# Re-timing of Vector-engine side work (link counts, radial turns, basis) into the message step, with link counting moved behind it

A Trainium2 kernel in Tile, reviewed for correctness before it was run.

## The reference

~~~python
import numpy as np
import jax
import jax.numpy as jnp
def _softmax(x, axis=-1):
    return jax.nn.softmax(x, axis=axis)
def _gelu(x):
    return jax.nn.gelu(x, approximate=True)
def _silu(x):
    return jax.nn.silu(x)
def _sigmoid(x):
    return jax.nn.sigmoid(x)
def _layernorm(x, axis=-1, eps=1e-05):
    m = jnp.mean(x, axis=axis, keepdims=True)
    v = jnp.var(x, axis=axis, keepdims=True)
    return (x - m) / jnp.sqrt(v + eps)
def _scatter_add(tgt, idx, src, axis=0):
    return tgt.at[idx].add(src)
def _segment_sum(src, seg, n):
    return jax.ops.segment_sum(src, seg, n)
kernel_name = 'mk_gnn_resnorm_d1_gnn_r8_2b60a8'
def setup_inputs(seed: int=0):
    np.random.seed(seed)
    _w = jnp.asarray
    def _rec_inputs():
        import jax
        import jax.numpy as jnp
        _gk = jax.random.key(seed)
        x = -8.776e-05 + 1 * jax.random.normal(jax.random.fold_in(_gk, 1), (1250, 512), jnp.float32)
        src = jax.random.randint(jax.random.fold_in(_gk, 2), (40000,), 0, 1250, jnp.int32)
        dst = jax.random.randint(jax.random.fold_in(_gk, 3), (40000,), 0, 1250, jnp.int32)
        _o = jnp.argsort(dst, stable=True)
        src = src[_o]
        dst = dst[_o]
        edge_attr_3 = -0.000369394 + 0.57735 * jax.random.normal(jax.random.fold_in(_gk, 11), (40000, 3), jnp.float32)
        edge_weight = jax.random.uniform(jax.random.fold_in(_gk, 13), (40000,), jnp.float32, 0.0, 1.39999)
        return (x, src, dst, edge_attr_3, edge_weight)
    x, src, dst, edge_attr_3, edge_weight = _rec_inputs()
    def _L0_gnn_setup():
        import jax, jax.numpy as jnp
        import numpy as np
        N_NODES = 1250
        N_EDGES = 20000
        R_CUT = 1.4415
        N_RBF = 20
        def silu(x):
            return x * jax.nn.sigmoid(x)
        def _painn_block(x, edge_index, edge_attr1, edge_attr2, W1, b1, W2, b2, W3, b3, U, V, Wu1, bu1, Wu2, bu2):
            src, dst = (edge_index[0], edge_index[1])
            E = src.shape[0]
            x_j = x[src]
            v_j = x_j[:, :384].reshape(E, 128, 3)
            s_j = x_j[:, 384:]
            s_j = silu(s_j @ W1 + b1) @ W3 + b3
            r = edge_attr2[:, None]
            n = jnp.arange(1, N_RBF + 1, dtype=x.dtype)
            rbf = jnp.sqrt(2.0 / R_CUT) * jnp.sin(n * jnp.pi * r / R_CUT) / r
            cutoff = 0.5 * (jnp.cos(jnp.pi * r / R_CUT) + 1.0) * (r < R_CUT)
            edge_basis = rbf * cutoff @ W2 + b2
            split = s_j * edge_basis
            s1, s2, s3 = (split[:, :128], split[:, 128:256], split[:, 256:])
            v_msg = v_j * s1[:, :, None] + s3[:, :, None] * edge_attr1[:, None, :]
            msg = jnp.concatenate([v_msg.reshape(E, 384), s2], axis=1)
            x = x + jax.ops.segment_sum(msg, dst, num_segments=N_NODES)
            x_j = x[src]
            v = x_j[:, :384].reshape(E, 3, 128)
            v = v @ U
            v_V = v @ V
            v = v.reshape(E, 128, 3)
            v_V = v_V.reshape(E, 128, 3)
            norm = jnp.linalg.norm(v_V, axis=2)
            s = x_j[:, 384:]
            h = silu(jnp.concatenate([norm, s], axis=1) @ Wu1 + bu1) @ Wu2 + bu2
            s1, s2, s3 = (h[:, :128], h[:, 128:256], h[:, 256:])
            v = v * s1[:, :, None]
            dot = jnp.einsum('ijk,ijk->ij', v, v_V)
            scal = dot + s3
            msg = jnp.concatenate([v.reshape(E, 384), scal], axis=1)
            x = x + jax.ops.segment_sum(msg, dst, num_segments=N_NODES)
            return x
        key = jax.random.key(seed)
        ks = jax.random.split(key, 12)
        x = jax.random.normal(ks[0], (N_NODES, 512), jnp.float32)
        edge_index = jax.random.randint(ks[1], (2, N_EDGES), 0, N_NODES, dtype=jnp.int64)
        ea1 = jax.random.normal(ks[2], (N_EDGES, 3), jnp.float32)
        edge_attr1 = ea1 / jnp.linalg.norm(ea1, axis=1, keepdims=True)
        edge_attr2 = jax.random.uniform(ks[3], (N_EDGES,), jnp.float32) * 1.3 + 0.1
        def lin(k, fi, fo):
            return (jax.random.normal(k, (fi, fo), jnp.float32) / np.sqrt(fi)).astype(jnp.float32)
        return {'x': x, 'edge_index': edge_index, 'edge_attr1': edge_attr1, 'edge_attr2': edge_attr2, 'W1': lin(ks[4], 128, 128), 'b1': jnp.zeros(128, jnp.float32), 'W2': lin(ks[5], 20, 384), 'b2': jnp.zeros(384, jnp.float32), 'W3': lin(ks[6], 128, 384), 'b3': jnp.zeros(384, jnp.float32), 'U': lin(ks[7], 128, 128), 'V': lin(ks[8], 128, 128), 'Wu1': lin(ks[9], 256, 128), 'bu1': jnp.zeros(128, jnp.float32), 'Wu2': lin(ks[10], 128, 384), 'bu2': jnp.zeros(384, jnp.float32)}
    _L0_gnn_all = _L0_gnn_setup()
    _L0_gnn_in = {k: v for k, v in _L0_gnn_all.items() if k in ('W1', 'b1', 'W2', 'b2', 'W3', 'b3', 'U', 'V', 'Wu1', 'bu1', 'Wu2', 'bu2')}
    del _L0_gnn_all
    return {'x': x, 'src': src, 'dst': dst, 'edge_attr_3': edge_attr_3, 'edge_weight': edge_weight, 'L0_gnn_W1': _L0_gnn_in['W1'], 'L0_gnn_b1': _L0_gnn_in['b1'], 'L0_gnn_W2': _L0_gnn_in['W2'], 'L0_gnn_b2': _L0_gnn_in['b2'], 'L0_gnn_W3': _L0_gnn_in['W3'], 'L0_gnn_b3': _L0_gnn_in['b3'], 'L0_gnn_U': _L0_gnn_in['U'], 'L0_gnn_V': _L0_gnn_in['V'], 'L0_gnn_Wu1': _L0_gnn_in['Wu1'], 'L0_gnn_bu1': _L0_gnn_in['bu1'], 'L0_gnn_Wu2': _L0_gnn_in['Wu2'], 'L0_gnn_bu2': _L0_gnn_in['bu2']}
def reference(x, src, dst, edge_attr_3, edge_weight, L0_gnn_W1, L0_gnn_b1, L0_gnn_W2, L0_gnn_b2, L0_gnn_W3, L0_gnn_b3, L0_gnn_U, L0_gnn_V, L0_gnn_Wu1, L0_gnn_bu1, L0_gnn_Wu2, L0_gnn_bu2):
    import jax
    import jax.numpy as jnp
    def _L0_gnn_ref(x, edge_index, edge_attr1, edge_attr2, W1, b1, W2, b2, W3, b3, U, V, Wu1, bu1, Wu2, bu2):
        import jax, jax.numpy as jnp
        import numpy as np
        N_NODES = 1250
        N_EDGES = 20000
        R_CUT = 1.4415
        N_RBF = 20
        def silu(x):
            return x * jax.nn.sigmoid(x)
        def _painn_block(x, edge_index, edge_attr1, edge_attr2, W1, b1, W2, b2, W3, b3, U, V, Wu1, bu1, Wu2, bu2):
            src, dst = (edge_index[0], edge_index[1])
            E = src.shape[0]
            x_j = x[src]
            v_j = x_j[:, :384].reshape(E, 128, 3)
            s_j = x_j[:, 384:]
            s_j = silu(s_j @ W1 + b1) @ W3 + b3
            r = edge_attr2[:, None]
            n = jnp.arange(1, N_RBF + 1, dtype=x.dtype)
            rbf = jnp.sqrt(2.0 / R_CUT) * jnp.sin(n * jnp.pi * r / R_CUT) / r
            cutoff = 0.5 * (jnp.cos(jnp.pi * r / R_CUT) + 1.0) * (r < R_CUT)
            edge_basis = rbf * cutoff @ W2 + b2
            split = s_j * edge_basis
            s1, s2, s3 = (split[:, :128], split[:, 128:256], split[:, 256:])
            v_msg = v_j * s1[:, :, None] + s3[:, :, None] * edge_attr1[:, None, :]
            msg = jnp.concatenate([v_msg.reshape(E, 384), s2], axis=1)
            x = x + jax.ops.segment_sum(msg, dst, num_segments=N_NODES)
            x_j = x[src]
            v = x_j[:, :384].reshape(E, 3, 128)
            v = v @ U
            v_V = v @ V
            v = v.reshape(E, 128, 3)
            v_V = v_V.reshape(E, 128, 3)
            norm = jnp.linalg.norm(v_V, axis=2)
            s = x_j[:, 384:]
            h = silu(jnp.concatenate([norm, s], axis=1) @ Wu1 + bu1) @ Wu2 + bu2
            s1, s2, s3 = (h[:, :128], h[:, 128:256], h[:, 256:])
            v = v * s1[:, :, None]
            dot = jnp.einsum('ijk,ijk->ij', v, v_V)
            scal = dot + s3
            msg = jnp.concatenate([v.reshape(E, 384), scal], axis=1)
            x = x + jax.ops.segment_sum(msg, dst, num_segments=N_NODES)
            return x
        return _painn_block(x, edge_index, edge_attr1, edge_attr2, W1, b1, W2, b2, W3, b3, U, V, Wu1, bu1, Wu2, bu2)
    edge_index = jnp.stack([src, dst])
    x = _layernorm(x + _L0_gnn_ref(x, edge_index, edge_attr_3, edge_weight, L0_gnn_W1, L0_gnn_b1, L0_gnn_W2, L0_gnn_b2, L0_gnn_W3, L0_gnn_b3, L0_gnn_U, L0_gnn_V, L0_gnn_Wu1, L0_gnn_bu1, L0_gnn_Wu2, L0_gnn_bu2), axis=-1)
    return x
_drawn_inputs = setup_inputs
def setup_inputs(seed=0):
    import zlib
    import numpy as np
    out = dict(_drawn_inputs(seed))
    spreads = {'L0_gnn_b1': (0.0, 0.1),
     'L0_gnn_b2': (0.0, 0.347),
     'L0_gnn_b3': (0.0, 0.1),
     'L0_gnn_bu1': (0.0, 2.0),
     'L0_gnn_bu2': (0.0, 2.0)}
    factors = {}
    for name, (base, spread) in spreads.items():
        noise = np.random.default_rng([zlib.crc32(name.encode()), seed]).standard_normal(out[name].shape)
        drawn = base * np.exp(spread * noise) if base else spread * noise
        out[name] = jnp.asarray(drawn.astype(out[name].dtype))
    for name, factor in factors.items():
        out[name] = (out[name] * factor).astype(out[name].dtype)
    return out
~~~

## The kernel before

This version passed the check below.

Parts that the change does not touch are left out, as marked.

~~~python
import itertools
import math
from contextlib import ExitStack
import numpy as np
import concourse.bass as bass
import concourse.tile as tile
from concourse import mybir
from concourse._compat import with_exitstack
F32 = mybir.dt.float32
F16 = mybir.dt.float16
BF16 = mybir.dt.bfloat16
F32R = mybir.dt.float32r
I32 = mybir.dt.int32
AF = mybir.ActivationFunctionType
ALU = mybir.AluOpType
AX = mybir.AxisListType
PSUM = bass.MemoryType.PSUM
P = 128
C = 128
V = 3 * C
R_CUT = 1.4415
N_RBF = 20
EPS = 1e-05
MAGIC = 12582912.0
TWO_PI = float(np.nextafter(np.float32(2.0 * math.pi), np.float32(0.0)))
NORM = 0.5 * math.sqrt(2.0 / R_CUT)
FEAT = 32
BIAS_ROWS = 65
CARRY = 4
CHUNK = 512
TPC = CHUNK // P
CPG = 4
SHARE = 16
MARGIN = 8
WIN = SHARE + 2 * MARGIN
GSPAN = CPG * SHARE
REACH = GSPAN - SHARE + WIN
KEPT = P - 2 * MARGIN
LOW = 256
PARTS = 5
PACK = 4096.0
REC = 8
GROUP = 4
LEAD = 3
LAG = 2
# ... lines 46 to 71 left out
):
# ... lines 73 to 75 left out
    NB = -(-n_nodes // P)
    tail = n_nodes - (NB - 1) * P
    NCH = -(-n_edges // CHUNK)
    NGR = -(-NCH // CPG)
    NCP = NGR * CPG
# ... lines 81 to 86 left out
    const = ctx.enter_context(tc.tile_pool(name="const", bufs=1))
    fields = ctx.enter_context(tc.tile_pool(name="fields", bufs=1))
    sh.counts = fields.tile([P, NB, NGR * GSPAN + REACH - GSPAN], F16, name="counts")
# ... lines 90 to 94 left out
    front = front_scope.enter_context(tc.tile_pool(name="front", bufs=1))
    ps_front = front_scope.enter_context(tc.tile_pool(name="ps_front", bufs=1, space=PSUM))
# ... lines 97 to 100 left out
    def load_edges(t, ap, per=1):
        flat = ap if per == 1 else ap.rearrange("e k -> (e k)")
        n = full * CHUNK * per
        nc.sync.dma_start(t[:full, :], flat[:n].rearrange("(c e) -> c e", e=CHUNK * per))
# ... lines 105 to 108 left out
    def numbers(shape, pattern, base, step, name):
        t = const.tile(shape, F32, name=name)
        nc.gpsimd.iota(
            t, pattern=pattern, base=base, channel_multiplier=step,
            allow_small_or_imprecise_dtypes=True,
        )
        return t
    def load(engine, ap, shape, name):
        t = const.tile(shape, F32, name=name)
        engine.dma_start(t, ap)
        return t
    warm = const.tile([P, 1], F32, name="warm")
    nc.vector.memset(warm, 0.0)
    bias_f = front.tile([BIAS_ROWS - 1 + 32, V + 2 * C], F32, name="bias_f")
    nc.vector.memset(bias_f, 0.0)
    sh.nodes = const.tile([P, NB * width], F32, name="nodes")
# ... lines 125 to 130 left out
    dst_r = front.tile([NCP, CHUNK], I32, name="dst_r")
    nc.gpsimd.memset(dst_r[unfilled:, :], inside)
    diff = front.tile([P, P], I32)
    nc.gpsimd.iota(diff, pattern=[[1, P]], base=0, channel_multiplier=-1)
    part = numbers([P, 1], [[0, 1]], 0, 1, "part")
    nc.gpsimd.memset(sh.src_r[unfilled:, :], 0.0)
    size = CPG * (V + 2 * C)
    sh.more = const.tile([P, 3 * size], F32, name="more")
# ... lines 139 to 163 left out
    ident = const.tile([P, P], F32)
    nc.vector.tensor_scalar(ident, diff, 0.0, None, op0=ALU.is_equal)
    ones = const.tile([P, P], F32)
    nc.vector.memset(ones, 1.0)
    sh.ones_r = const.tile([BIAS_ROWS, P], BF16, name="ones_r")
    nc.vector.tensor_copy(sh.ones_r, ones[:BIAS_ROWS, :])
    share = front.tile([NCP, 1], F32)
# ... lines 171 to 173 left out
    w2_sb = const.tile([P, V], F32)
# ... lines 175 to 187 left out
    sh.number = const.tile([P, 2 * P], F16, name="number")
    nc.gpsimd.iota(
        sh.number, pattern=[[1, 2 * P]], base=0, channel_multiplier=0,
        allow_small_or_imprecise_dtypes=True,
    )
    sh.basis = const.tile([P, TPC * CPG, FEAT], F32, name="basis")
    nc.gpsimd.memset(sh.basis[:, :, N_RBF:], 0.0)
    nc.gpsimd.memset(sh.basis[:, :, N_RBF], 1.0)
    sh.node_x = const.tile([P, width], F32, name="node_x")
    nc.gpsimd.memset(sh.node_x, 0.0)
    sh.ones, sh.ident, sh.lane, sh.part, sh.half_n = ones, ident, lane, part, half_n
    sh.carried = fields.tile([P, NGR, TPC * CPG, CARRY], F32, name="carried")
    sh.attr, sh.local = sh.carried[:, :, :, :3], sh.carried[:, :, :, 3]
    sh.weight = fields.tile([P, NGR, TPC * CPG], F32, name="weight")
    sh.src_i = fields.tile([P, NGR, TPC * CPG], I32, name="src_i")
    sh.src_f = fields.tile([P, NGR, TPC * CPG], F32, name="src_f")
    sh.table1 = tc.dram_tile([NB * P, V + 2 * C], F32, name="table1")
    sh.table2 = tc.dram_tile([NB * P, width], F32, name="table2")
    def by_tile(ps, t, col, per, to, bufs=2):
        tp = ps.tile([P, TPC, P], F32, name="tp", bufs=bufs)
# ... lines 208 to 215 left out
    sh.h_t = const.tile([C, NB * P], F32, name="h_t")
    by_block = sh.h_t.rearrange("c (b p) -> c b p", p=P)
    def turn_s(blocks):
        tp = ps_front.tile([P, 4 * P], F32, name="xs", bufs=2)
# ... lines 220 to 222 left out
        s_t = front.tile([C, 4 * P], F32, name="s_t", bufs=3)
        nc.scalar.copy(s_t[:, :n], tp[:, :n])
        return s_t[:, :n]
    def inner_layer(s_t, blocks):
        step = blocks[1] - blocks[0]
        hp = ps_front.tile([C, 4 * P], F32, name="pp", bufs=4)[:, : len(blocks) * P]
# ... lines 229 to 233 left out
    sh.bias = const.tile([BIAS_ROWS, V + 2 * C], BF16, name="bias")
# ... lines 235 to 249 left out
    def make_rows(blocks):
        for b in blocks:
            pp = ps_front.tile([P, 4 * P], F32, name="pp", bufs=4)[:, :V]
# ... lines 253 to 261 left out
    row_i = front.tile([P, 1], I32)
    nc.vector.tensor_copy(row_i, part)
    nc.vector.tensor_scalar(row_i, row_i, -WIN, None, op0=ALU.bitwise_and)
    place = front.tile([P, 3], F32)
# ... lines 266 to 275 left out
    sh.sel = const.tile([P, 2, P], F32, name="sel")
# ... lines 277 to 279 left out
    local_r = front.tile([NCP, CHUNK], F32)
    nc.vector.tensor_scalar(local_r, dst_r, share, None, op0=ALU.subtract)
    ends = front.tile([NCP, 2], F32)
    nc.vector.tensor_reduce(ends[:, 0:1], local_r, AX.X, ALU.min)
    make_rows((2,))
    inner_layer(next_s, (5, 6, 7, 8))
    nc.vector.tensor_reduce(ends[:, 1:2], local_r, AX.X, ALU.max)
    misses = front.tile([NCP, 1], F32)
    nc.vector.tensor_scalar(ends[:, 1:2], ends[:, 1:2], float(WIN - 1), None, op0=ALU.is_gt)
    nc.vector.scalar_tensor_tensor(
        misses, ends[:, 0:1], 0.0, ends[:, 1:2], op0=ALU.is_lt, op1=ALU.max
    )
    missed_i = fields.tile([1, 1], I32)
    missed = ps_front.tile([1, 1], F32)
# ... lines 294 to 320 left out
def places(sh, b):
    low = MARGIN if b == 0 else 0
    return low, min(P, sh.n_nodes + MARGIN - b * P), b * P - MARGIN + low
def by_sixteen(n):
# ... lines 325 to 337 left out
def turns(nc, rbf, r, half_n, n):
    ratio = rbf.tile([P, n], F32, name="ratio")
    nc.vector.tensor_scalar(ratio, r, 1.0 / R_CUT, 1.0, op0=ALU.mult, op1=ALU.min)
    turn = rbf.tile([P, n, N_RBF + 1], F32, name="turn")
# ... lines 342 to 347 left out
    whole = rbf.tile([P, n, N_RBF + 1], F32, name="whole")
# ... lines 349 to 351 left out
def waves(nc, rbf, turn, n):
    wave = rbf.tile([P, n, N_RBF + 1], F32, name="wave")
    nc.scalar.activation(wave, turn, AF.Sin, scale=TWO_PI)
    return wave
def damp(nc, rbf, r, wave, basis, n):
    inv = rbf.tile([P, n], F32, name="inv")
    nc.vector.reciprocal(inv, r)
    nc.vector.scalar_tensor_tensor(inv, r, R_CUT, inv, op0=ALU.is_lt, op1=ALU.mult)
    cut = rbf.tile([P, n], F32, name="cut")
# ... lines 361 to 367 left out
def second_table(tc, sh):
    nc = tc.nc
    NB, width, x1, ident = sh.NB, sh.width, sh.x1, sh.ident
    with tc.tile_pool(name="upd1", bufs=1) as one, tc.tile_pool(
        name="upd2", bufs=1
    ) as two, tc.tile_pool(name="ps_upd", bufs=1, space=PSUM) as ps_upd:
        vu = one.tile([P, NB, V], F32)
        vv = one.tile([P, NB, V], F32)
# ... lines 376 to 379 left out
        for b in range(NB):
            tp = ps_upd.tile([P, 4, P], F32, name="tp", bufs=2)
            for i in range(4):
                nc.tensor.transpose(tp[:, i, :], x1[:, b, i * C : (i + 1) * C], ident)
            x_t = two.tile([P, 3, P], F32)
            nc.vector.tensor_copy(x_t, tp[:, :3, :])
            nc.scalar.copy(s_t[:, b, :], tp[:, 3, :])
            vu_p = ps_upd.tile([P, 3, C], F32)
            vut_p = ps_upd.tile([C, 3, P], F32)
# ... lines 389 to 395 left out
            vu_t = two.tile([C, 3, P], F32)
            nc.vector.tensor_copy(vu_t, vut_p)
            vv_p = ps_upd.tile([P, 3, C], F32)
# ... lines 399 to 402 left out
            square = two.tile([P, V], F32)
# ... lines 404 to 408 left out
        for b in range(NB):
            np_ = ps_upd.tile([P, P], F32, name="tp", bufs=2)
            nc.tensor.transpose(np_, length[:, b, :], ident)
            n_t = two.tile([C, P], F32)
            nc.vector.tensor_copy(n_t, np_)
            hp = ps_upd.tile([C, P], F32)
            nc.tensor.matmul(hp, sh.wu1_sb[:, 0, :], n_t, start=True, stop=False)
            nc.tensor.matmul(hp, sh.wu1_sb[:, 1, :], s_t[:, b, :], start=False, stop=True)
            h_t = two.tile([C, P], F32)
            nc.scalar.activation(h_t, hp, AF.Silu, bias=sh.bu1_sb)
            sp = ps_upd.tile([P, 2, C], F32)
# ... lines 420 to 423 left out
            s13 = two.tile([P, 2, C], F32)
            nc.vector.tensor_add(s13, sp, sh.bu2_sb)
            row = two.tile([P, width], F32)
# ... lines 427 to 431 left out
            prod = two.tile([P, V], F32)
            nc.vector.tensor_mul(prod, row[:, :V], vv[:, b, :])
            dot = two.tile([P, C], F32)
# ... lines 435 to 439 left out
def normalize(tc, sh, pool, row, y, low, high, node):
    nc = tc.nc
    stats = pool.tile([P, 6], F32, name="stats")
    nc.vector.bn_stats(stats, row)
    moments = pool.tile([P, 2], F32, name="moments")
    nc.vector.bn_aggr(moments, stats)
    scale = pool.tile([P, 1], F32, name="scale")
# ... lines 447 to 454 left out
def first_table(tc, sh):
    nc = tc.nc
    NB = sh.NB
    with tc.tile_pool(name="node1", bufs=1) as one, tc.tile_pool(
        name="node2", bufs=2
    ) as two, tc.tile_pool(name="ps_node", bufs=2, space=PSUM) as ps_node:
        s_t = one.tile([C, NB * P], F32)
        h_t = one.tile([C, NB * P], F32)
        for b0 in range(0, NB, 4):
            n = min(4, NB - b0)
            cols = slice(b0 * P, (b0 + n) * P)
            tp = ps_node.tile([P, 4 * P], F32)
# ... lines 467 to 469 left out
            hp = ps_node.tile([C, 4 * P], F32)
            nc.tensor.matmul(hp[:, : n * P], sh.w1_sb, s_t[:, cols], start=True, stop=True)
            nc.scalar.activation(h_t[:, cols], hp[:, : n * P], AF.Silu, bias=sh.b1_sb)
        for b in range(NB):
            pp = ps_node.tile([P, V], F32)
            nc.tensor.matmul(pp, sh.ones_r, sh.bias[:, :V], start=True, stop=False)
            nc.tensor.matmul(pp, h_t[:, b * P : (b + 1) * P], sh.w3_sb, start=False, stop=True)
            table_row(nc, sh, pp, b, two.tile([P, V + 2 * C], F32, name="row"))
# ... lines 478 to 485 left out
def windowed(tc, sh):
# ... lines 487 to 490 left out
    NP = NB * P
    BANK = 512
    EPG = TPC * CPG
    CASTS = 2
    FADES = 4
# ... lines 496 to 498 left out
    def lanes(g, i, j):
        c = g * CPG + j
        if c >= NCH:
            return 0
        n = CHUNK if c < NCH - 1 else last_rows
        return max(0, min(P, n - i * P))
    batches = [(g, i) for g in range(NGR) for i in range(TPC) if lanes(g, i, 0)]
    NT = len(batches)
    def tiles(g, i):
        return [j for j in range(CPG) if lanes(g, i, j)]
    def runs(g, i):
        out = []
        for j in tiles(g, i):
            if out and lanes(g, i, out[-1][-1]) == lanes(g, i, j):
                out[-1].append(j)
            else:
                out.append([j])
        return [(slice(js[0], js[-1] + 1), len(js), lanes(g, i, js[0])) for js in out]
    def group_rows(g):
        return max(j + 1 for j in range(CPG) if lanes(g, 0, j)) * WIN
    def last_tile(g, j):
        return max(i for i in range(TPC) if lanes(g, i, j))
    resid = tc.dram_tile([NP, width], F32, name="resid")
    spilled = tc.dram_tile([(NB + 2) * P, width], F32, name="spilled")
    counts = sh.counts
    by_group = counts.rearrange("s (p h) n -> s h p n", h=2)
    with tc.tile_pool(
        name="msg", bufs=4
    ) as pool, tc.manual_schedule(), ExitStack() as banks:
        number = sh.number
        turn = pool.tile([P, 2, EPG, N_RBF], F32, name="turn", bufs=1)
        upper, lower = (
            pool.tile([P, NB, width], F32R, name=name, bufs=1) for name in ("upper", "lower")
        )
        NE = NGR * EPG
        every = sh.weight.rearrange("p g t -> p (g t)")
        inv = pool.tile([P, V], F32, name="vv", bufs=1)[:, :NE]
        ratio = pool.tile([P, NE], F32, name="ratio", bufs=1)
        quarter = pool.tile([P, 1], F32, name="quarter", bufs=1)
        eps = pool.tile([P, 1], F32, name="eps", bufs=1)
        rooted = pool.tile([P, 1], F32, name="rooted", bufs=1)
        fade = pool.tile([P, NE], F32, name="fade", bufs=1)
        src_f = sh.src_f.rearrange("p g t -> p (g t)")
        low = pool.tile([P, NE], F32, name="low", bufs=1)
        worth, less = every, src_f
        magic = pool.tile([P, 2], F32, name="magic", bufs=1)
        column = pool.tile([P, NE, 2], F16, name="column", bufs=1)
        part = pool.tile([P, V], F32, name="square", bufs=1)[:, :NE]
# ... lines 547 to 584 left out
        sums = {1: pool.tile([P, width], F32, name="sums_1", bufs=2)}
        def work():
            return ps_work.tile([P, BANK], F32, name="work")
# ... lines 588 to 591 left out
        def gather(t, behind=None):
            g, i = batches[t]
            rows_t = next(rooms)
            for j in tiles(g, i):
# ... lines 596 to 604 left out
                if behind is not None and j == 0:
                    tc.add_manual_dep(
# ... lines 607 to 610 left out
            rows_of[t] = rows_t
        def make_turns(g, n, part):
            shape = [P, n, EPG, N_RBF]
            args = turn[:, :n].rearrange("p g t n -> p (g t n)")
# ... lines 615 to 639 left out
        def bring_fades(g):
            n = min(FADES, NGR - g) * EPG
            nc.scalar.copy(fades_at[:, :n], fade[:, g * EPG : g * EPG + n])
            for k in range(0, n, EPG):
                fading[g + k // EPG] = fades_at[:, k : k + EPG]
        def make_basis(g):
            nc.vector.tensor_mul(
                basis[:, :, :N_RBF],
                turn[:, (g + 1) % 2 if g else 0],
                fading.pop(g)[:, :, None].to_broadcast([P, EPG, N_RBF]),
            )
        def turn_basis(g):
# ... lines 652 to 657 left out
            turned[g] = pool.tile([P, TPC, P], F32, name="basis_t", bufs=2)
# ... lines 659 to 665 left out
        def make_hot(t):
            g, i = batches[t]
            hots[t] = pool.tile([P, CPG, WIN], F32, name="hot", bufs=3)
            spread[t] = pool.tile([P, CPG, 3, WIN], F32, name="spread", bufs=3)
# ... lines 670 to 690 left out
        def distances(t):
            g, i = batches[t]
            onehots[t] = pool.tile([P, CPG, P], F16, name="one", bufs=3)
# ... lines 694 to 708 left out
        def new_banks(name, sizes):
            factor_banks.close()
            banks.push(factor_banks)
            of = factor_banks.enter_context(tc.tile_pool(name=name, bufs=1, space=PSUM))
            return [
                of.tile([P, n, BANK], F32, name=f"{name}_{k}") for k, n in enumerate(sizes)
# ... lines 715 to 724 left out
                )
            return made
        def messages(t):
            g, i = batches[t]
            msg = rows_of.pop(t)
            for js, n, m in runs(g, i):
                nc.vector.tensor_mul(msg[:m, js, V:], msg[:m, js, V:], factors_of(t, js)[:m, :, C:V])
            for js, n, m in runs(g, i):
                nc.vector.tensor_mul(
                    msg[:m, js, :V].rearrange("p t (k c) -> p t k c", k=3),
                    msg[:m, js, :V].rearrange("p t (k c) -> p t k c", k=3),
                    factors_of(t, js)[:m, :, None, :C].to_broadcast([m, n, 3, C]),
                )
            make_pair(t)
            if t + 1 < NT:
                make_hot(t + 1)
                make_spread(t + 1)
            msgs[t] = msg
        def make_pair(t):
            g, i = batches[t]
            pair = pool.tile([P, CPG, PARTS * WIN], F16, name="pair", bufs=2)
            for js, n, m in runs(g, i):
                e = g * EPG + i * CPG + js.start
                shape = [m, n, PARTS * WIN // 2, 2]
                nc.vector.tensor_tensor(
                    pair[:m, js, :].rearrange("p t (l h) -> p t l h", h=2),
                    number[:m, : PARTS * WIN].rearrange("p (l h) -> p l h", h=2)[
# ... lines 752 to 757 left out
        def add_messages(t):
            g, i = batches[t]
            if i == 0:
                aggs[g] = ps_sum.tile([P, width], F32, name="agg")
# ... lines 762 to 767 left out
            for c in range(3):
                for j in js:
# ... lines 770 to 774 left out
                    )
        def count_links(t):
            g, i = batches[t]
            if i == 0:
# ... lines 779 to 795 left out
        def close_group(g):
            agg, rows = aggs.pop(g), group_rows(g)
            if g % 2 == 0:
                assert rows == P
                sums[g] = pool.tile([P, width], F32, name="sums_0", bufs=1)
                nc.scalar.copy(sums[g], agg)
            else:
                own = min(rows, KEPT)
                nc.scalar.copy(sums[g][:own, :], agg[:own, :])
            if g < NGR - 1:
                close_links(g)
            if g % 2 and g + 2 < NGR:
                assert rows == P
                sums[g + 2] = pool.tile([P, width], F32, name="sums_1", bufs=2)
# ... lines 810 to 815 left out
        def close_links(g):
            adj = links(g)
            if g + 1 < NGR:
                passed[g + 1] = pool.tile([P, PARTS, REACH - GSPAN], F32, name="passed", bufs=1)
                nc.scalar.copy(passed[g + 1], adj[:, :, GSPAN:])
            high = pool.tile([P, PARTS, GSPAN], F32, name="high", bufs=1)
# ... lines 822 to 825 left out
        def kept(g, h):
            return by_group[:, h, :, g * GSPAN : (g + 1) * GSPAN]
        def low_counts(g):
            nc.vector.scalar_tensor_tensor(
                kept(g, 0), kept(g, 1), -PACK, links(g)[:, :, :GSPAN], op0=ALU.mult, op1=ALU.add
# ... lines 831 to 839 left out
        def sum_block(b, k):
            if k == 0:
                blks[b] = (
                    work() if b < NB - 1 else ps_sum.tile([P, BANK], F32, name="begun")
# ... lines 844 to 852 left out
        QUARTER = P // 4
        def fetch_part(b, k):
            low, high, node = places(sh, b)
            first, end = max(low, k * QUARTER), min(high, (k + 1) * QUARTER)
            at_node = node + first - low
            for i, j in by_sixteen(end - first):
# ... lines 859 to 861 left out
        def after_factors(got):
            tc.add_manual_dep(
# ... lines 864 to 870 left out
        def take_block(b):
            blk, xb = blks.pop(b), node_x
            x1 = pool.tile([P, width], F32, name="x1", bufs=3)
# ... lines 874 to 887 left out
        def turn_nodes(b):
            tp = work() if b < NB - 1 else ps_sum.tile([P, width], F32, name="agg")
# ... lines 890 to 893 left out
            x_t = pool.tile([P, 4, P], F32, name="x_t", bufs=1)
            nc.scalar.copy(x_t.rearrange("p i n -> p (i n)"), tp)
            upd[b] = [x_t]
        def times_u(b):
            x_t = upd[b][0]
            vu_p = work() if b < NB - 1 else ps_sum.tile([P, BANK], F32, name="adj")
# ... lines 900 to 903 left out
            vu = pool.tile([P, V], F32, name="vu", bufs=1)
            nc.scalar.copy(vu, vu_p[:, :V])
            upd[b].insert(1, vu)
        def times_uv(b):
            x_t = upd[b][0]
            vv_p = work() if b < NB - 1 else ps_sum.tile([P, BANK], F32, name="begun")
# ... lines 910 to 913 left out
            square = pool.tile([P, V], F32, name="square", bufs=1)
            nc.scalar.activation(square, vv_p[:, :V], AF.Square)
            vv = vv_p[:, :V]
            if b < NB - 1:
                vv = pool.tile([P, V], F32, name="vv", bufs=1)
                nc.scalar.copy(vv, vv_p[:, :V])
            upd[b].extend((vv, square))
        def over_parts(out, flat, first):
            parts = flat.rearrange("p (c k) -> p k c", k=3)
            for k in range(3):
                lhs, rhs = (parts[:, k, :], ident) if first else (ident, parts[:, k, :])
                nc.tensor.matmul(out, lhs, rhs, start=(first and k == 0), stop=(k == 2))
        def add_parts(b):
            flat = upd[b].pop()
            total = pool.tile([P, C], F32, name="s1", bufs=1)
# ... lines 929 to 932 left out
        def lengths(b):
            square = upd[b].pop()
            tp = work()
            if b in by_vector:
                nc.tensor.transpose(tp[:, :P], square, ident)
            else:
                over_parts(tp[:, :P], square, True)
            upd[b].append(tp)
# ... lines 941 to 944 left out
        def root(b):
            tp = upd[b].pop()
            n_t = pool.tile([C, P], F32, name="n_t", bufs=1)
# ... lines 948 to 955 left out
        def curve(b):
            hp = upd[b][0]
            h_t = pool.tile([C, P], F32, name="h_t", bufs=1)
# ... lines 959 to 979 left out
        def keep_scale(b):
            sp = upd[b].pop()
            s1 = pool.tile([P, C], F32, name="s1", bufs=1)
# ... lines 983 to 998 left out
        def dot_ahead(b):
            vu, vv = upd[b][1:3]
            prod = pool.tile([P, V], F32, name="square", bufs=1)
            nc.vector.tensor_mul(prod, vu, vv)
            dot = pool.tile([P, V], F32, name="vv", bufs=1)[:, :C]
# ... lines 1004 to 1007 left out
        def dot_row(b):
# ... lines 1009 to 1014 left out
            if b < NB - 2:
                prod = pool.tile([P, V], F32, name="square", bufs=1)
# ... lines 1017 to 1036 left out
        def part_row(b, k):
            cols = slice(0, width if b < NB - 1 else V)
            to = upper[:, b, cols]
            if k == 0:
                nc.scalar.copy(to, x1s[b][:, cols])
            else:
                nc.vector.tensor_sub(lower[:, b, cols], x1s[b][:, cols], to.bitcast(F32))
        accs, rest, ended = {}, {}, []
        KEPT_APART = 4
        in_factors = (1, 3, 5, 2)
        out_banks = {}
        def accumulator(b):
# ... lines 1049 to 1053 left out
            return ps_sum.tile([P, width], F32, name=name)
# ... lines 1055 to 1059 left out
        def load_begun(first):
            to = five_rows()
            nc.sync.dma_start(to, rows_from(spilled, first, 5))
            for k in range(5):
                b = row_order[first + k][0]
                if b < KEPT_APART:
                    partial.setdefault(b, []).append(to[:, k, :])
                else:
                    rest[b] = to[:, k, :]
        def load_rest():
# ... lines 1070 to 1077 left out
        def behind_rows(made):
            if ended:
                tc.add_manual_dep(
# ... lines 1081 to 1084 left out
        def cast_counts(copy, name, bufs, size, blocks):
            to = pool.tile([P, size, P], F32R, name=name, bufs=bufs)
            n = 0
            for begin, end, b, wide in blocks:
# ... lines 1089 to 1095 left out
                for k in range(m):
                    casts[(begin, b + k) if wide > 1 else (begin + k, b)] = to[:, n + k, :]
                n += m
        def products(acc, b, first, end, start, stop):
# ... lines 1100 to 1107 left out
        def begin_out(chain, a):
            b, begin, end = chain
            if a == begin:
                accs[b] = ps_sum.tile([P, BANK], F32, name="begun")
# ... lines 1112 to 1114 left out
        def copy_begun(b, chain=None):
            to = pool.tile([P, width], F32, name="begun", bufs=1)
            nc.scalar.copy(to, accs.pop(b))
            if b < KEPT_APART:
                store_begun(chain, to)
            else:
                rest[b] = to
        def store_begun(chain, to):
# ... lines 1123 to 1130 left out
        def add_out(b, first, end):
            new = b not in accs
            if new:
                accs[b] = accumulator(b)
            products(accs[b], b, first, end, new, end == NB)
        ending = {}
        def end_out(b, by_vector):
            row = rest.pop(b)
            nc.vector.tensor_add(row, row, accs.pop(b))
            stats = pool.tile([P, 6], F32, name="stats")
            nc.vector.bn_stats(stats, row)
            moments = pool.tile([P, 2], F32, name="moments")
            nc.vector.bn_aggr(moments, stats)
            scale = pool.tile([P, 2], F32, name="scale")
            nc.scalar.activation(scale[:, 0:1], moments[:, 1:2], AF.Sqrt, bias=eps)
            if not by_vector:
                nc.scalar.activation(scale[:, 1:2], moments[:, 0:1], AF.Identity, scale=-1.0)
            ending[b] = row, scale, moments[:, 0:1]
        def norm_out(b, queues=()):
            row, scale, mean = ending.pop(b)
            nc.vector.reciprocal(scale[:, 0:1], scale[:, 0:1])
            if not queues:
                nc.scalar.activation(scale[:, 1:2], scale[:, 1:2], AF.Identity, scale=scale[:, 0:1])
                nc.scalar.activation(
# ... lines 1155 to 1162 left out
                    op0=ALU.subtract, op1=ALU.mult,
                )
                store_out(b, queue, cols)
        def store_out(b, queue, cols=slice(0, width)):
            row = ending[b]
            low, high, node = places(sh, b)
            for i, j in by_sixteen(high - low):
                queue.dma_start(
                    sh.out[node + i : node + j, cols], row[low + i : low + j, cols]
                )
        last_step = {}
        for t, (g, _) in enumerate(batches):
            last_step[g] = t
        first, early, late, dve, mid = {}, {}, {}, {}, {}
        def at(when, step, rank, fn, *args):
            when.setdefault(step, []).append((rank, fn, args))
        for g in range(NGR):
            end = last_step[g] + 1
            at(early, end, 0, close_group, g)
            if g == NGR - 1:
                at(dve, end - 4, 9, clear_unused, g)
                at(early, end, 0.3, close_links, g)
            at(dve, end, 5, low_counts, g)
        for t in range(NT):
            if t + 1 < NT:
                at(first, t, 9, distances, t + 1)
                at(early, t, 5, mark_sources, t + 1)
        for g in range(1, NGR, 2):
            base, n = 4 * g - 4, min(2, NGR - g)
            at(dve, max(0, base - 3), 4, make_turns, g, n, 0)
            at(dve, max(0, base - 2), 5, make_turns, g, n, 1)
            at(dve, base - 1 if base else 1, 6, make_turns, g, n, 2)
            at(dve, base + 1, 7, make_turns, g, n, 3)
            at(dve, base + 2, 5, make_basis, g)
            at(first, base + 3, 1, turn_basis, g)
            if n > 1:
                at(dve, base + 3, 4, make_basis, g + 1)
                at(early, base + 5, 1, turn_basis, g + 1)
        begins, ends = [], {}
        for b in range(NB):
            begin = last_step[2 * b + 1] + 1
            begins.append(begin)
            if b < NB - 1:
                assert begin == 8 * b + 8
                at(late, begin, 1, sum_block, b, 0)
                at(first, begin + 1, 1, sum_block, b, 1)
                links_at = (
                    (dve, 1, 1, take_block), (dve, 2, 6, keep_rest), (early, 3, 6, turn_nodes),
                    (early, 4, 1, times_u), (late, 4, 1, times_uv), (late, 5, 1, lengths),
                    (first, 6, 3, root), (late, 6, 1, hidden), (first, 7, 1, curve),
                    (late, 7, 1, factors), (dve, 8, 1, scale_row), (dve, 9, 3, dot_row),
                )
                last = (early, 10, 6)
                if b == NB - 2:
                    links_at = (
                        (dve, 1, 1, take_block), (dve, 2, 6, keep_rest), (early, 2, 1, turn_nodes),
                        (early, 3, 1, times_u), (late, 3, 1, times_uv), (late, 4, 1, lengths),
                        (early, 5, 6, root), (early, 6, 1, hidden), (early, 6, 6, curve),
                        (first, 8, 5, factors), (first, 8, 6, keep_scale), (first, 8, 7, scale_row),
# ... lines 1222 to 1224 left out
                elif b == NB - 3:
                    last = (late, 10, 1)
            else:
                at(early, begin, 0.1, sum_block, b, 0)
                at(early, begin, 0.35, sum_block, b, 1)
                links_at = (
                    (dve, 0, 3, take_block), (dve, 2, 4, keep_rest), (early, 1, 6, turn_nodes),
                    (early, 2, 1, times_uv), (late, 2, 1, times_u), (late, 3, 1, lengths),
                    (first, 4, 3, root), (early, 4, 1, hidden), (first, 5, 1, curve),
                    (early, 5, 1, factors), (dve, 6, 1, scale_row),
# ... lines 1235 to 1237 left out
            if b in by_vector:
                if b < NB - 1:
                    at(first, begin + 4, 0, add_parts, b)
                    at(early, begin + 8, -0.9, add_parts, b)
                else:
                    at(dve, begin + 2, 3, add_parts, b)
                    at(dve, begin + 2, 3.5, dot_ahead, b)
            if b < NB - 1:
                for k in range(4):
                    at(mid, begin - 5 + k, 1, fetch_part, b, k)
            else:
                at(dve, begin - 3, 9, fetch_nodes, b)
            if b < KEPT_APART:
                for k in range(4):
                    at(mid, begin + 7 + k // 2, 2, keep_part, b, k)
            for when, step, rank, fn in links_at:
                at(when, begin + step, rank, fn, b)
            when, step, rank = last
            if begin + step < NT:
                ends[b] = end = begin + step
                at(when, end, rank, end_row, b)
                parts = (first, end + 1, 2), (dve, end + 1, 6)
            else:
                ends[b] = end = begin + step
                at(when, end, rank, end_row, b)
# ... lines 1263 to 1278 left out
        slots = (
            (0, early), (0, late), (1, late), (2, early), (2, late), (3, early), (3, late),
            (4, early), (4, late), (5, late), (6, late), (7, early), (7, late), (7, late),
        )
        after = 0
        free_slots = [(8 * c + step, when) for c in range(3, NB) for step, when in slots]
        for chain, a in units:
            ready = max(ends[a] + 2, last_step[2 * chain[0] + 1] + 3, after)
            while free_slots[0][0] < ready:
                free_slots.pop(0)
# ... lines 1289 to 1327 left out
        spare = (
            (early, 0, 1), (late, 0, 2), (early, 1, 2), (late, 2, 1), (late, 3, 1),
            (late, 4, 2), (early, 5, 2), (late, 5, 4),
        )
        left = iter(units)
# ... lines 1333 to 1344 left out
        ):
            blocks = [(begun.get(b, 0), old, b, 1) for b in bs]
            by = nc.scalar.copy if bs == (6, 4) else copy
            at(when, step, rank, cast_counts, by, "cast", CASTS, NB - 1, blocks)
        def run(when, step):
            for _, fn, args in sorted(when.get(step, []), key=lambda task: task[0]):
                fn(*args)
        att_r, wgt_r = sh.att_r, sh.wgt_r
        def turn_u():
            tp = work()
            nc.tensor.transpose(tp[:, :C], sh.u_sb, ident)
            ut = pool.tile([C, P], F32, name="n_t", bufs=1)
            nc.scalar.copy(ut, tp[:, :C])
            upd["ut"] = ut
        def make_uv():
            tp = work()
            nc.tensor.matmul(tp[:, :C], upd.pop("ut"), sh.v_sb, start=True, stop=True)
            nc.scalar.copy(uv_sb, tp[:, :C])
        at(late, 1, 1, turn_u)
        at(late, 2, 1, make_uv)
        def turn_weights():
            sh.by_tile(ps_rows, wgt_r, 0, 1, sh.weight)
        def turn_attr(k):
            sh.by_tile(ps_rows, att_r, k, 3, sh.attr[:, :, :, k])
        uv_sb = pool.tile([C, C], F32, name="uv", bufs=1)
        with tc.tile_pool(name="ps_rows", bufs=1, space=PSUM) as ps_rows:
# ... lines 1371 to 1373 left out
            for k in range(4):
                make_turns(0, 1, k)
            for k in range(3):
                turn_attr(k)
            fades(0)
            fades(1)
            make_basis(0)
            split_sources(0)
            split_sources(1)
            nc.vector.memset(sums[1][P - WIN :, :], 0.0)
        ps_work = banks.enter_context(tc.tile_pool(name="ps_work", bufs=1, space=PSUM))
        ps_sum = banks.enter_context(tc.tile_pool(name="ps_sum", bufs=1, space=PSUM))
        [eb] = new_banks("eb", [CPG])
        made_in.update({t: eb for t in range(NT - 3)})
        all_links = ps_sum.tile([P, BANK], F32, name="adj")
# ... lines 1389 to 1400 left out
        make_spread(0)
        for t in range(max(*first, *early, *late, *dve, *mid) + 1):
            if t < NT:
                messages(t)
            if t == NT - 4:
                assert all(len(tiles(*batches[u])) == CPG // 2 for u in range(NT - 3, NT))
                made_in[NT - 3], made_in[NT - 2] = new_banks("halves", [CPG // 2] * 2)
                made_in[NT - 1] = made_in[NT - 3]
            if t == NT - 1:
                out_banks.update(zip(in_factors, new_banks("out", [1] * CPG), strict=True))
            run(first, t)
            if 1 <= t <= NT:
                add_messages(t - 1)
                count_links(t - 1)
            run(early, t)
            if t + 1 < NT - 2:
                made = edge_factors(t + 1)
            if t + 1 in (NT - 3, NT - 2):
                edge_factors(t + 2)
            if t + ahead < NT:
                gather(t + ahead, made if t + ahead < NT - 2 else None)
            run(mid, t)
            run(late, t)
            run(dve, t)
        soon_out = 0, 1, 2
        for k, rows in enumerate((upper, lower)):
            for b in soon_out:
                nc.tensor.matmul(
                    accs[b], casts[old, b], rows[:, old, :], start=False, stop=(k == 1)
                )
        order = (0, 1, 2, 3, 5, 6, 4, 7, old, old - 1)
        first_out = {b: begun.get(b, 0) for b in (4, 6, 7, old - 1)} | {3: old, 5: old}
        out_behind = {0: (3, 5, 6), 1: (4, 7, old), 6: (old - 1,)}
        for k in range(NB):
            if k > 1:
# ... lines 1436 to 1445 left out
def _general(ctx, tc, sh):
# ... lines 1447 to 1455 left out
    EP = max(p for p in range(1, P + 1) if n_edges % p == 0)
    EJ = n_edges // EP
    NG = n_edges // (GROUP * P) + NB
    NT = NG * GROUP
    edges = ctx.enter_context(tc.tile_pool(name="edges", bufs=1))
    sh.bu2_sb = edges.tile([P, 2, C], F32, name="bu2_sb")
# ... lines 1462 to 1472 left out
    sort_pool = sort_scope.enter_context(tc.tile_pool(name="sort", bufs=1))
    dst_i = sort_pool.tile([EP, EJ], I32)
    nc.sync.dma_start(dst_i, sh.dst.rearrange("(p j) -> p j", p=EP))
    src_e = sort_pool.tile([EP, EJ], I32)
    nc.sync.dma_start(src_e, sh.src.rearrange("(p j) -> p j", p=EP))
    attr_e = sort_pool.tile([EP, EJ, 3], F32)
# ... lines 1479 to 1482 left out
    before = edges.tile([P, P], F32)
    diff = sort_pool.tile([P, P], I32)
    nc.gpsimd.iota(diff, pattern=[[1, P]], base=0, channel_multiplier=-1)
    nc.vector.tensor_scalar(before, diff, 0.0, None, op0=ALU.is_gt)
    ones = sort_pool.tile([P, EJ], F32)
    nc.vector.memset(ones, 1.0)
    group_no = edges.tile([P, NG], F32)
    nc.gpsimd.iota(
        group_no, pattern=[[1, NG]], base=0, channel_multiplier=0,
        allow_small_or_imprecise_dtypes=True,
    )
# ... lines 1494 to 1497 left out
    slots = edges.tile([P, NT, REC], F32)
# ... lines 1499 to 1502 left out
    blk_i = sort_pool.tile([EP, EJ], I32)
    nc.vector.tensor_scalar(blk_i, dst_i, 7, None, op0=ALU.logical_shift_right)
    low_i = sort_pool.tile([EP, EJ], I32)
    nc.vector.tensor_scalar(low_i, dst_i, P - 1, None, op0=ALU.bitwise_and)
    rec_e = sort_pool.tile([EP, EJ, REC], F32)
# ... lines 1508 to 1514 left out
    upto = sort_pool.tile([EP, NB, EJ], F32)
# ... lines 1516 to 1520 left out
    total = sort_pool.tile([EP, NB], F32)
    nc.vector.tensor_copy(total, upto[:, :, EJ - 1])
    start = edges.tile([P, NB], F32)
    end = edges.tile([P, NB], F32)
    first = sort_pool.tile([EP, NB], F32)
    with tc.tile_pool(name="ps_sort", bufs=1, space=PSUM) as ps_sort:
        rows_before = ps_sort.tile([EP, NB], F32)
        nc.tensor.matmul(rows_before, before[:EP, :EP], total, start=True, stop=True)
        count = ps_sort.tile([P, NB], F32)
        nc.tensor.matmul(count, ones[:EP, :P], total, start=True, stop=True)
        groups_i = edges.tile([P, NB], I32)
# ... lines 1532 to 1535 left out
        groups = edges.tile([P, NB], F32)
        nc.vector.tensor_scalar(groups, groups_i, 1.0, None, op0=ALU.max)
        nc.vector.tensor_tensor_scan(end, ones[:, :NB], groups, 0.0, op0=ALU.mult, op1=ALU.add)
        nc.vector.tensor_sub(start, end, groups)
# ... lines 1540 to 1548 left out
    slot = sort_pool.tile([EP, EJ], F32)
    nc.vector.tensor_reduce(slot, upto.rearrange("p b j -> p j b"), AX.X, ALU.add)
    slot_i = sort_pool.tile([EP, EJ], I32)
    nc.vector.tensor_copy(slot_i, slot)
    tile_i = sort_pool.tile([EP, EJ], I32)
    nc.vector.tensor_scalar(tile_i, slot_i, 7, None, op0=ALU.logical_shift_right)
    lane_i = sort_pool.tile([EP, EJ], I32)
    nc.vector.tensor_scalar(lane_i, slot_i, P - 1, None, op0=ALU.bitwise_and)
    row_i = sort_pool.tile([EP, EJ], I32)
# ... lines 1558 to 1569 left out
    keep = edges.tile([P, NG], F32)
# ... lines 1571 to 1575 left out
    last_f = edges.tile([P, NB], F32)
    nc.vector.tensor_scalar(last_f, end, -1.0, float(P), op0=ALU.add, op1=ALU.mult)
    last_i = edges.tile([P, NB], I32)
# ... lines 1579 to 1582 left out
    for st in scatters:
        tc.add_manual_dep(got.ins, st.ins.name, sync, reason="it reads all edges' records")
    src_i = edges.tile([P, NT], I32)
    nc.vector.tensor_copy(src_i, slots[:, :, 5])
    basis = edges.tile([P, NT, FEAT], F32)
    nc.gpsimd.memset(basis[:, :, N_RBF:], 0.0)
    nc.gpsimd.memset(basis[:, :, N_RBF], 1.0)
    NQ = 8
    TQ = NT // NQ
    with tc.tile_pool(name="rbf", bufs=2) as rbf:
# ... lines 1593 to 1596 left out
    def edge_sums(table, sums, begin, finish, add, pool, ps_agg):
# ... lines 1598 to 1600 left out
        def close_group(g):
            total_g = pool.tile([P, width], F32, name="total_g", bufs=4)
# ... lines 1603 to 1607 left out
        for step in range(NT + LAG):
            t = step
            if t < NT:
                rows_t = pool.tile([P, wide], F32, name="rows_t", bufs=3)
# ... lines 1612 to 1618 left out
                hots[t] = pool.tile([P, P], F32, name="hot", bufs=4)
                nc.vector.tensor_scalar(hots[t], lane, slots[:, t, 4:5], None, op0=ALU.is_equal)
            t = step - LAG
            if t >= 0:
                g, i = divmod(t, GROUP)
                if i == 0:
                    aggs[g] = ps_agg.tile([P, width], F32, name="agg")
# ... lines 1626 to 1631 left out
        for b in range(NB):
            block = pool.tile([P, width], F32, name="block", bufs=4)
# ... lines 1634 to 1640 left out
    with tc.tile_pool(name="msg", bufs=4) as pool, tc.tile_pool(
        name="ps_agg", bufs=2, space=PSUM
    ) as ps_agg, tc.tile_pool(name="ps_eb", bufs=4, space=PSUM) as ps_eb, tc.tile_pool(
        name="ps_bt", bufs=2, space=PSUM
    ) as ps_bt, tc.manual_schedule():
        basis_t, ebs, msgs = {}, {}, {}
        def turn_basis(g):
            tp = ps_bt.tile([P, P], F32, name="tp")
# ... lines 1649 to 1651 left out
            basis_t[g] = pool.tile([P, P], F32, name="basis_t")
            nc.scalar.copy(basis_t[g], tp)
        def edge_factors(t):
# ... lines 1655 to 1657 left out
            ebs[t] = ps_eb.tile([P, V], F32, name="eb")
# ... lines 1659 to 1662 left out
        def begin1(t, rows_t):
# ... lines 1664 to 1666 left out
            msg = pool.tile([P, V + 2 * C], F32, name="msg")
            nc.vector.tensor_mul(msg[:, V:], rows_t[:, V:], eb[:, C:])
            along = pool.tile([P, V], F32, name="along")
# ... lines 1670 to 1696 left out
    with tc.tile_pool(name="fin", bufs=3) as pool, tc.tile_pool(
        name="ps_fin", bufs=2, space=PSUM
    ) as ps_agg:
        nc.vector.tensor_add(xt, xt, x1)
        def add2(b, block):
            nc.vector.tensor_add(x1[:, b, :], xt[:, b, :], block)
            n = P if b < NB - 1 else sh.tail
            y = pool.tile([P, width], F32, name="y")
            normalize(tc, sh, pool, x1[:, b, :], y, 0, n, b * P)
# ... lines 1706 to 1708 left out
_INS = [
# ... lines 1710 to 1713 left out
_OUTS = [((1250, 512), "float32")]
def kernel(**inputs):
# ... lines 1716 to 1719 left out
    for name in _INS:
        a = np.ascontiguousarray(inputs[name])
        arrays[f"in_{name}_dram"] = a
        args.append(
            nc.dram_tensor(
# ... lines 1725 to 1727 left out
    for i, (shape, dtype) in enumerate(_OUTS):
        args.append(
            nc.dram_tensor(
# ... lines 1731 to 1738 left out
~~~

## The change

The change adds a schedule slot, `amid`, that runs inside `messages(t)` after the factor multiplies and before `make_pair(t)`. The low halves of the link counts, the first part of the radial turns and the basis products move there from the end of a step. In steps with such work, `count_links(t - 1)` is issued after the edge factors and the gather, so TensorE does not stand behind the Vector reads. The last part of the turns moves to the `early` slot. The arithmetic is meant to stay the same, with less idle time between engines.

~~~diff
--- before.py
+++ after.py
@@ -734,8 +734,9 @@
                     msg[:m, js, :V].rearrange("p t (k c) -> p t k c", k=3),
                     msg[:m, js, :V].rearrange("p t (k c) -> p t k c", k=3),
                     factors_of(t, js)[:m, :, None, :C].to_broadcast([m, n, 3, C]),
                 )
+            run(amid, t)
             make_pair(t)
             if t + 1 < NT:
                 make_hot(t + 1)
                 make_spread(t + 1)
@@ -1172,32 +1173,38 @@
                 )
         last_step = {}
         for t, (g, _) in enumerate(batches):
             last_step[g] = t
-        first, early, late, dve, mid = {}, {}, {}, {}, {}
+        first, early, late, dve, mid, amid = {}, {}, {}, {}, {}, {}
         def at(when, step, rank, fn, *args):
             when.setdefault(step, []).append((rank, fn, args))
         for g in range(NGR):
             end = last_step[g] + 1
             at(early, end, 0, close_group, g)
             if g == NGR - 1:
                 at(dve, end - 4, 9, clear_unused, g)
                 at(early, end, 0.3, close_links, g)
-            at(dve, end, 5, low_counts, g)
+            if end + 1 < NT:
+                at(amid, end + 1, 1, low_counts, g)
+            else:
+                at(dve, end, 5, low_counts, g)
         for t in range(NT):
             if t + 1 < NT:
                 at(first, t, 9, distances, t + 1)
                 at(early, t, 5, mark_sources, t + 1)
         for g in range(1, NGR, 2):
             base, n = 4 * g - 4, min(2, NGR - g)
-            at(dve, max(0, base - 3), 4, make_turns, g, n, 0)
+            if base:
+                at(amid, base - 3, 4, make_turns, g, n, 0)
+            else:
+                at(dve, 0, 4, make_turns, g, n, 0)
             at(dve, max(0, base - 2), 5, make_turns, g, n, 1)
             at(dve, base - 1 if base else 1, 6, make_turns, g, n, 2)
-            at(dve, base + 1, 7, make_turns, g, n, 3)
-            at(dve, base + 2, 5, make_basis, g)
+            at(*((early, base + 1, 5.5) if base else (dve, 1, 7)), make_turns, g, n, 3)
+            at(amid, base + 2, 5, make_basis, g)
             at(first, base + 3, 1, turn_basis, g)
             if n > 1:
-                at(dve, base + 3, 4, make_basis, g + 1)
+                at(amid, base + 3, 4, make_basis, g + 1)
                 at(early, base + 5, 1, turn_basis, g + 1)
         begins, ends = [], {}
         for b in range(NB):
             begin = last_step[2 * b + 1] + 1
@@ -1410,16 +1417,19 @@
                 out_banks.update(zip(in_factors, new_banks("out", [1] * CPG), strict=True))
             run(first, t)
             if 1 <= t <= NT:
                 add_messages(t - 1)
-                count_links(t - 1)
+                if t not in amid:
+                    count_links(t - 1)
             run(early, t)
             if t + 1 < NT - 2:
                 made = edge_factors(t + 1)
             if t + 1 in (NT - 3, NT - 2):
                 edge_factors(t + 2)
             if t + ahead < NT:
                 gather(t + ahead, made if t + ahead < NT - 2 else None)
+            if t in amid:
+                count_links(t - 1)
             run(mid, t)
             run(late, t)
             run(dve, t)
         soon_out = 0, 1, 2
~~~

## The check

The check is the build for the chip, then a run in the instruction-level simulator with its race detector on. The run must end, and the outputs must be finite and agree with the reference within bounds. The ways it can end:

A. it passes
B. a data race: two accesses to the same memory (SBUF, PSUM or DRAM) that nothing orders, a PSUM bank conflict among them
C. a semaphore race: a wait that different increments can meet, or an increment or clear that is not ordered with a wait and can change what the wait sees
D. deadlock or hang: instructions wait on each other for ever, whether the build finds the cycle, the simulator stops, or the run times out
E. NaN or inf turns up in an output or on the way
F. wrong values: finite, but they differ from the reference by more than the check allows
G. a read of memory that was never written or still holds another tile's data, or an access out of bounds
H. the build refuses the kernel: no space, an operand or instruction that the hardware rules do not allow, or a check of the builder such as low-precision accumulation
I. the chip stops the program with an error

## The review, before the run

Sizes first. 40000 edges give NCH = 79 and NGR = 20. Every group has four batches, so NT = 80, `last_step[g]` = 4g+3 and `end` = 4g+4. The `amid` keys are 5, 9, …, 77 (`low_counts`), 5, 13, …, 69 (`make_turns` part 0), 2, 10, …, 74 (`make_basis(g)`) and 3, 11, …, 67 (`make_basis(g + 1)`).

**Basis buffer: least trust.** `sh.basis` is one const tile, `[P, TPC * CPG, FEAT]`, with no group index. `make_basis` writes `basis[:, :, :N_RBF]`, and `turn_basis` transposes it into `turned[g]`. The safe order is make(g), turn(g), make(g+1), turn(g+1).

In the old version, step base+3 ran `turn_basis(g)` in `first` and then `make_basis(g + 1)` in `dve`, at the end of the step.

Now `make_basis(g + 1)` is `at(amid, base + 3, 4, …)`, and `amid` runs inside `messages(t)`. The main loop calls `messages(t)` before `run(first, t)`, while `at(first, base + 3, 1, turn_basis, g)` is unchanged.

Trace for g = 1, base = 0:
- Step 2, in `messages(2)`: basis := group 1.
- Step 3, in `messages(3)`: basis := group 2.
- Step 3, in `first`: `turn_basis(1)` reads basis, which holds group 2.
- Step 5, in `early`: `turn_basis(2)` reads group 2, correctly.

The same happens for g = 1, 3, …, 17, nine groups. Group 19 has n = 1 and escapes. About 9·4·512 = 18432 of 40000 edges get another group's radial basis.

Tile's dependencies follow program order. The second write is therefore ordered before the read, with no race, no unwritten bytes and no NaN. The factors are finite and belong to other edges, so the first-layer messages of nearly half the edges are wrong. That passes through the node update, the second sum and the layernorm, far above rounding.

**Fades.** `make_basis` pops `fading[g]`, so a `bring_fades` issued later in the same step would raise a KeyError at build. Its call site is not shown. `min(FADES, NGR - g)` suggests batches beginning at 1, 5, 9, …. The boundary would then lie between make(4) at step 11 and make(5) at step 18, which leaves room. A small chance remains.

**Link bank.** `low_counts(g)` reads `links(g)` and `kept(g, 1)`. `close_links(g)` runs in `early` at 4g+4, before `amid` at 4g+5. The next group's first `count_links(4g+4)` comes later in step 4g+5, after `run(amid, t)`, so the bank is read before it restarts. Group 19 stays in `dve` at step 80. Safe.

**Deferred `count_links`.** No `amid` key is a multiple of 4, so `close_group` at 4g+4 always follows its group's last count. `pair` has bufs=2: `make_pair(t+1)` reuses the slot of t-1, whose count is issued in step t. `one` has bufs=3, also enough. `passed` is written at 4g+4 and next at 4g+8. Safe.

**Turn buffer.** Parts 0 to 3 run at base-3, base-2, base-1 and base+1, and `make_basis(g)` follows at base+2. The next pair's part 0 comes at base+5, after `make_basis(g + 1)` at base+3. Moving part 3 to `early` keeps this order. Safe.

**Deadlock.** Under `manual_schedule` the moved instructions wait only on earlier ones. `edge_factors(t + 1)` waits on Vector multiplies already issued, and none of those needs the deferred count. Safe.

**PSUM and space.** No tile or pool is added. Same-bank accesses remain ordered by Tile, which matters because the PSUM page of the Trainium skill says two engines in one bank and quadrant at once raise an error.

**Consumers of low counts.** Chain casts start no earlier than `dve` of `last_step + 2`, after the new `low_counts` in `amid` of the same step. Safe as far as shown.

Chances: A 5%, B 1%, C 1%, D 2%, E 1%, F 85%, G 1%, H 4%, I 0%.

Forecast: F.

## The result

The version gave wrong values.

~~~text
output 0 (1250, 512): relative error 8.607e-01 (under 2e-2 is asked for); farthest at (576, 504): -6.849423885345459 for 12.54155158996582
~~~

## Why

**The fault.** Two lines of the schedule no longer fit together:

- `at(amid, base + 3, 4, make_basis, g + 1)`, which replaces `at(dve, base + 3, 4, make_basis, g + 1)`;
- `at(first, base + 3, 1, turn_basis, g)`, which is unchanged.

`sh.basis` is made once, as `const.tile([P, TPC * CPG, FEAT], F32, name="basis")`, with no group axis. `make_basis` overwrites `basis[:, :, :N_RBF]` whichever group it serves. `turn_basis` then fills `turned[g]`.

The new slot runs through `run(amid, t)` inside `messages(t)`. The main loop calls `messages(t)` before `run(first, t)`; `run(dve, t)` comes last. The move from `dve` to `amid` therefore carried the write from after the read to before it, within one step.

**Order for g = 1, base = 0:**

1. Step 2, `messages(2)`: basis receives group 1.
2. Step 3, `messages(3)`: basis receives group 2.
3. Step 3, `run(first, 3)`: `turn_basis(1)` reads basis, now group 2.
4. Step 5, `run(early, 5)`: `turn_basis(2)` reads group 2, which is right.

This repeats for g = 1, 3, …, 17. Group 19 has n = 1 and no second write. Nine groups of 4 · 512 edges make 18432 of 40000 edges that use the basis of the edge at the same place one group later.

Tile orders the accesses as the code issues them, so there is no race and no unwritten byte. All values stay finite. The basis holds sin(nπr/R)/r times the cutoff, whose size changes strongly with r, so another edge's row is a gross error. It enters the first message sum, the node update and the second sum. `relative error 8.607e-01` fits an error of that kind and is far above rounding; its size was not derived.

**Repair.** None is shown. The smallest is to restore `at(dve, base + 3, 4, make_basis, g + 1)` (not run). The second write then follows `turn_basis(g)` in step base+3 and precedes `turn_basis(g + 1)` in step base+5. That cures the order itself.

An alternative is `turn_basis(g)` at `first`, base+2, which follows `make_basis(g)` of the same step (not run, and the body of `turn_basis`, with its PSUM use, is not shown).

Moving the write to `amid` at base+4 would be wrong. Step base+4 is a multiple of 4, so `if t in amid` would push `count_links(t - 1)` behind `close_group`, which runs in `early` of that step and closes the links.

**Parts without a share in it, as far as the shown lines go.** `make_basis(g)` in `amid` at base+2 still precedes its reader. The moved `make_turns` parts keep their order to `make_basis`. `low_counts` at 4g+5 precedes the first deferred count of the next group. The deferred `count_links` stays within `pair` (two buffers) and `one` (three).

**Not settled.** No run isolates one moved line, so a second, smaller fault is not excluded. Some consumers of the counts, most of the body of `turn_basis` and the calls of `bring_fades` are left out. That the local `basis` is `sh.basis` is inferred. The place `(576, 504)` does not discriminate, since the second sum gathers from updated nodes all over the graph.

## On a chip

Yes: the wrong order is in the instruction order itself, and the synchronisation that Tile derives from it enforces that order, so a chip would return the same kind of finite wrong values without an error. This rests on the code; no chip run is shown.

## The review in hindsight

The review forecast F and named the cause. The deciding step was to place both ends of the single basis buffer in the main loop: "The main loop calls `messages(t)` before `run(first, t)`, while `at(first, base + 3, 1, turn_basis, g)` is unchanged." It then wrote out steps 2, 3 and 5 for g = 1 and saw group 2 in the buffer when group 1 was read.

It also drew the right consequence for the letter. Because the dependencies follow program order, an early overwrite is neither a race nor an unwritten read, so of the check's tests it is the comparison with the reference that can catch it.

The count of nine groups and 18432 edges follows from NGR = 20 and the condition `if n > 1`, and explains why the error is large. The other moves were each checked against their reader. The result shows no flaw in those checks, though no run tests them apart.

## What to carry to other kernels

When work moves to another slot of a software schedule, write down where that slot stands inside a step and compare it with every reader and writer of the same buffer in that step and the steps around it, including tasks the change does not touch. A buffer with one copy and no group index depends on strict alternation of write and read; moving only the write by part of a step can break it. A framework that orders accesses by program order will enforce the wrong order without a complaint, and the fault can then show as nothing but finite wrong values.
